# A change to a kernel

A Trainium2 kernel in Tile. Each change is traced through the code before it is run; then its result is given, and at the end why.

## The inputs

From the reference program:

~~~python
kernel_name = 'mk_xattn_seq_d4_seqx_r8_d3ba6f'
~~~

The reference program's inputs, by name, type and shape:

~~~text
x: float32 [32, 64, 256]
ctx_2048: float32 [32, 64, 256]
mask_1x1xSxS2_fc1: float32 [1, 1, 64, 64]
mask_Bx1xSxS2_ff1: float32 [32, 1, 64, 64]
mask_BxS2_bf1: bool [32, 64]
L0_xattn_ln1_s: float32 [256]
L0_xattn_ln1_b: float32 [256]
L0_xattn_w_qkv: float32 [256, 768]
L0_xattn_b_qkv: float32 [768]
L0_xattn_w_ao: float32 [256, 256]
L0_xattn_b_ao: float32 [256]
L0_xattn_ln2_s: float32 [256]
L0_xattn_ln2_b: float32 [256]
L0_xattn_w_q: float32 [256, 256]
L0_xattn_b_q: float32 [256]
L0_xattn_w_kv: float32 [256, 512]
L0_xattn_b_kv: float32 [512]
L0_xattn_w_co: float32 [256, 256]
L0_xattn_b_co: float32 [256]
L0_xattn_ln3_s: float32 [256]
L0_xattn_ln3_b: float32 [256]
L0_xattn_w1: float32 [256, 1024]
L0_xattn_b1: float32 [1024]
L0_xattn_w2: float32 [1024, 256]
L0_xattn_b2: float32 [256]
L1_xattn_ln1_w: float32 [256]
L1_xattn_ln1_b: float32 [256]
L1_xattn_ln2_w: float32 [256]
L1_xattn_ln2_b: float32 [256]
L1_xattn_maa_x: float32 [256]
L1_xattn_maa_w1: float32 [256, 160]
L1_xattn_maa_w2: float32 [5, 32, 256]
L1_xattn_maa_stack: float32 [1, 5, 256]
L1_xattn_time_decay: float32 [256]
L1_xattn_td_w1: float32 [256, 64]
L1_xattn_td_w2: float32 [64, 256]
L1_xattn_u: float32 [32, 8, 1]
L1_xattn_Wr: float32 [256, 256]
L1_xattn_Wk: float32 [256, 256]
L1_xattn_Wv: float32 [256, 256]
L1_xattn_Wg: float32 [256, 256]
L1_xattn_Wo: float32 [256, 256]
L1_xattn_gn_w: float32 [256]
L1_xattn_gn_b: float32 [256]
L1_xattn_ffn_maa_k: float32 [256]
L1_xattn_ffn_maa_r: float32 [256]
L1_xattn_Wfk: float32 [256, 256]
L1_xattn_Wfr: float32 [256, 256]
L1_xattn_Wfv: float32 [256, 256]
L2_xattn_ln1_scale: float32 [256]
L2_xattn_ln1_offset: float32 [256]
L2_xattn_wq1: float32 [256, 2048]
L2_xattn_bq1: float32 [2048]
L2_xattn_wk1: float32 [256, 2048]
L2_xattn_bk1: float32 [2048]
L2_xattn_wv1: float32 [256, 2048]
L2_xattn_bv1: float32 [2048]
L2_xattn_wo1: float32 [2048, 256]
L2_xattn_bo1: float32 [256]
L2_xattn_bias_k1: float32 [1, 1, 16, 128]
L2_xattn_bias_v1: float32 [1, 1, 16, 128]
L2_xattn_ln2_scale: float32 [256]
L2_xattn_ln2_offset: float32 [256]
L2_xattn_wq2: float32 [256, 2048]
L2_xattn_bq2: float32 [2048]
L2_xattn_wk2: float32 [256, 2048]
L2_xattn_bk2: float32 [2048]
L2_xattn_wv2: float32 [256, 2048]
L2_xattn_bv2: float32 [2048]
L2_xattn_wo2: float32 [2048, 256]
L2_xattn_bo2: float32 [256]
L2_xattn_bias_k2: float32 [1, 1, 16, 128]
L2_xattn_bias_v2: float32 [1, 1, 16, 128]
L2_xattn_ln_mlp_scale: float32 [256]
L2_xattn_ln_mlp_offset: float32 [256]
L2_xattn_w_fc1: float32 [256, 1024]
L2_xattn_b_fc1: float32 [1024]
L2_xattn_w_fc2: float32 [1024, 256]
L2_xattn_b_fc2: float32 [256]
L3_xattn_ln1_w: float32 [256]
L3_xattn_ln1_b: float32 [256]
L3_xattn_q_w: float32 [256, 256]
L3_xattn_q_b: float32 [256]
L3_xattn_k_w: float32 [256, 256]
L3_xattn_k_b: float32 [256]
L3_xattn_v_w: float32 [256, 256]
L3_xattn_v_b: float32 [256]
L3_xattn_cproj_w: float32 [256, 256]
L3_xattn_cproj_b: float32 [256]
L3_xattn_ln2_w: float32 [256]
L3_xattn_ln2_b: float32 [256]
L3_xattn_fc_w: float32 [256, 1024]
L3_xattn_fc_b: float32 [1024]
L3_xattn_proj_w: float32 [1024, 256]
L3_xattn_proj_b: float32 [256]
~~~

## The kernel

This version passes the check below.

~~~python
import math
from contextlib import ExitStack
import concourse.bass as bass
import concourse.tile as tile
from concourse import mybir
from concourse._compat import with_exitstack
F32 = mybir.dt.float32
U8 = mybir.dt.uint8
AF = mybir.ActivationFunctionType
ALU = mybir.AluOpType
AX = mybir.AxisListType
P = 128
B, S, D = 32, 64, 256
NT = B * S
G = 4
GT = NT // G
GB = B // G
NC = D // P
EPS = 1e-05
FMAX = 3.4028234663852886e38
WSLOT = 2048
C_ID, C_ONES, C_HB, C_HB8, C_SEL, C_GAT, C_M0, C_M1 = 0, 128, 256, 384, 512, 1536, 2560, 2561
C_N = 2562
VECS = [
    ("L0_xattn_ln1_s", 2), ("L0_xattn_ln1_b", 2), ("L0_xattn_b_qkv", 6), ("L0_xattn_b_ao", 2),
    ("L0_xattn_ln2_s", 2), ("L0_xattn_ln2_b", 2), ("L0_xattn_b_q", 2), ("L0_xattn_b_kv", 4),
    ("L0_xattn_b_co", 2), ("L0_xattn_ln3_s", 2), ("L0_xattn_ln3_b", 2), ("L0_xattn_b1", 8),
    ("L0_xattn_b2", 2),
    ("L1_xattn_ln1_w", 2), ("L1_xattn_ln1_b", 2), ("L1_xattn_ln2_w", 2), ("L1_xattn_ln2_b", 2),
    ("L1_xattn_maa_x", 2), ("L1_xattn_maa_stack", 10), ("L1_xattn_time_decay", 2),
    ("L1_xattn_u", 2), ("L1_xattn_gn_w", 2), ("L1_xattn_gn_b", 2), ("L1_xattn_ffn_maa_k", 2),
    ("L1_xattn_ffn_maa_r", 2),
    ("L2_xattn_ln1_scale", 2), ("L2_xattn_ln1_offset", 2), ("L2_xattn_bq1", 16),
    ("L2_xattn_bk1", 16), ("L2_xattn_bo1", 2), ("L2_xattn_bias_k1", 16), ("L2_xattn_bias_v1", 16),
    ("L2_xattn_ln2_scale", 2), ("L2_xattn_ln2_offset", 2), ("L2_xattn_bq2", 16),
    ("L2_xattn_bk2", 16), ("L2_xattn_bo2", 2), ("L2_xattn_bias_k2", 16), ("L2_xattn_bias_v2", 16),
    ("L2_xattn_ln_mlp_scale", 2), ("L2_xattn_ln_mlp_offset", 2), ("L2_xattn_b_fc1", 8),
    ("L2_xattn_b_fc2", 2),
    ("L3_xattn_ln1_w", 2), ("L3_xattn_ln1_b", 2), ("L3_xattn_q_b", 2), ("L3_xattn_k_b", 2),
    ("L3_xattn_v_b", 2), ("L3_xattn_cproj_b", 2), ("L3_xattn_ln2_w", 2), ("L3_xattn_ln2_b", 2),
    ("L3_xattn_fc_b", 8), ("L3_xattn_proj_b", 2),
]
VAT, _n = {}, 0
for _name, _c in VECS:
    VAT[_name] = _n
    _n += _c
NV = _n
L0A, L0B, L0C, L0D, L1A, L1B, L1C, L2A = 0, 1, 2, 3, 4, 5, 6, 7
L2F1, L2F2, L3A, L3B, L3C, NSLOT = 23, 24, 25, 26, 27, 28
@with_exitstack
def kernel_body(
    ctx: ExitStack,
    tc: tile.TileContext,
    xT: bass.AP,
    cT: bass.AP,
    s0: bass.AP,
    m_self: bass.AP,
    m_cross: bass.AP,
    m_key: bass.AP,
    vecs: bass.AP,
    vrow: bass.AP,
    wts: bass.AP,
    cst: bass.AP,
    out: bass.AP,
    upto: int = 4,
):
    nc = tc.nc
    V, A, PL, PE = nc.vector, nc.scalar, nc.gpsimd, nc.tensor
    cp = ctx.enter_context(tc.tile_pool(name="cp", bufs=1))
    xp = ctx.enter_context(tc.tile_pool(name="xp", bufs=1))
    wp = ctx.enter_context(tc.tile_pool(name="wp", bufs=5))
    lp = ctx.enter_context(tc.tile_pool(name="lp", bufs=2))
    ps1 = ctx.enter_context(tc.tile_pool(name="ps1", bufs=4, space=bass.MemoryType.PSUM))
    ps2 = ctx.enter_context(tc.tile_pool(name="ps2", bufs=2, space=bass.MemoryType.PSUM))
    def bank(name):
        return ps1.tile([P, 512], F32, tag="b1", name=name)
    def banks(name):
        return ps2.tile([P, 2, 512], F32, tag="b2", name=name)
    ct = cp.tile([P, C_N], F32, name="ct")
    nc.sync.dma_start(ct[:, :C_SEL], cst[:, :C_SEL])
    nc.sync.dma_start(ct[:, C_SEL:], cst[:, C_SEL:])
    vt = cp.tile([P, NV], F32, name="vt")
    nc.sync.dma_start(vt, vecs)
    eps = cp.tile([P, 1], F32, name="eps")
    V.memset(eps, EPS)
    ident = ct[:, C_ID : C_ID + P]
    ones = ct[:, C_ONES : C_ONES + P]
    hb = ct[:, C_HB : C_HB + P]
    hb8 = ct[:, C_HB8 : C_HB8 + P]
    m0 = ct[:, C_M0 : C_M0 + 1]
    m1 = ct[:, C_M1 : C_M1 + 1]
    def vec(name, i=0):
        at = VAT[name] + i
        return vt[:, at : at + 1]
    xs, cs = [], []
    for g in range(G):
        xg = xp.tile([P, NC, GT], F32, name=f"x{g}")
        nc.sync.dma_start(xg, xT[:, g])
        xs.append(xg)
        if g == 0:
            w_first = wp.tile([P, WSLOT], F32, tag="w", name="w_first")
            nc.sync.dma_start(w_first, wts[L0A])
    for g in range(G):
        cg = xp.tile([P, NC, GT], F32, name=f"c{g}")
        nc.gpsimd.dma_start(cg, cT[:, g])
        cs.append(cg)
    def slot(i):
        if i == L0A:
            return w_first
        w = wp.tile([P, WSLOT], F32, tag="w", name=f"w{i}")
        nc.sync.dma_start(w, wts[i])
        return w
    def linear(ps, w, at, n, m, y, k=NC, cols=P):
        for kc in range(k):
            o = at + kc * n + m * P
            PE.matmul(ps, w[:, o : o + cols], y[:, kc, :], start=(kc == 0), stop=(kc == k - 1))
    def norm(xg, mat, wname, bname, pool, nm, shared=True, y=None):
        xc = pool.tile([P, NC, GT], F32, tag="n_xc", name=f"xc_{nm}")
        sq = pool.tile([P, NC, GT], F32, tag="n_sq", name=f"sq_{nm}")
        if y is None:
            y = pool.tile([P, NC, GT], F32, tag="n_y", name=f"y_{nm}")
        if shared:
            mp = bank(f"mp_{nm}")
            for c in range(NC):
                PE.matmul(mp, mat, xg[:, c, :], start=(c == 0), stop=(c == NC - 1))
            V.tensor_tensor(xc, xg, mp.unsqueeze(1).to_broadcast([P, NC, GT]), ALU.subtract)
            A.activation(sq, xc, AF.Square)
            vp = bank(f"vp_{nm}")
            for c in range(NC):
                PE.matmul(vp, mat, sq[:, c, :], start=(c == 0), stop=(c == NC - 1))
            rs = pool.tile([P, GT], F32, tag="n_rs", name=f"rs_{nm}")
            A.activation(rs, vp, AF.Sqrt, bias=eps)
            V.reciprocal(rs, rs)
            PL.tensor_tensor(y, xc, rs.unsqueeze(1).to_broadcast([P, NC, GT]), ALU.mult)
        else:
            mp = banks(f"mp_{nm}")
            for c in range(NC):
                PE.matmul(mp[:, c, :], mat, xg[:, c, :], start=True, stop=True)
            V.tensor_tensor(xc, xg, mp, ALU.subtract)
            A.activation(sq, xc, AF.Square)
            vp = banks(f"vp_{nm}")
            for c in range(NC):
                PE.matmul(vp[:, c, :], mat, sq[:, c, :], start=True, stop=True)
            A.activation(sq, vp, AF.Sqrt, bias=eps)
            V.reciprocal(sq, sq)
            PL.tensor_tensor(y, xc, sq, ALU.mult)
        for c in range(NC):
            V.tensor_scalar(y[:, c, :], y[:, c, :], vec(wname, c), vec(bname, c), ALU.mult, ALU.add)
        return y
    def softmax(s, src, n, keys, pool, nm, scale=1.0):
        mx = pool.tile([P, n], F32, tag="sm_mx", name=f"mx_{nm}")
        V.tensor_reduce(mx, src, AX.X, ALU.max)
        mb = mx
        if len(src.shape) == 4:
            mb = mx.rearrange("p (a b) -> p a b", a=src.shape[1])
        to = s
        if len(src.shape) == 4:
            to = s.rearrange("p (a b) k -> p a b k", a=src.shape[1])
        V.tensor_tensor(to, src, mb.unsqueeze(len(mb.shape)).to_broadcast(list(src.shape)), ALU.subtract)
        A.activation(s, s, AF.Exp, scale=scale)
        sm = pool.tile([P, n], F32, tag="sm_sum", name=f"sm_{nm}")
        V.tensor_reduce(sm, s, AX.X, ALU.add)
        V.reciprocal(sm, sm)
        return sm
    def transposed(p, pool, nm):
        tp = bank(f"tp_{nm}")
        for bp in range(4):
            PE.transpose(tp[:, bp * P : (bp + 1) * P], p[:, 2 * bp : 2 * bp + 2, :], ident)
        pt = pool.tile([P, 4, P], F32, tag="pt", name=f"pt_{nm}")
        A.copy(pt.rearrange("p a b -> p (a b)"), tp)
        return pt
    def attn16(g, yq, ykv, wq, wk, wv, bq, bk, bv, masked, pool, nm):
        qb = pool.tile([P, NC, GB, 2, S], F32, tag="qb", name=f"qb_{nm}")
        kT = pool.tile([P, NC, GT], F32, tag="kT", name=f"kT_{nm}")
        v = pool.tile([P, 4, D], F32, tag="v", name=f"v_{nm}")
        oT = pool.tile([P, NC, GT], F32, tag="oT", name=f"oT_{nm}")
        for c in range(NC):
            qp = bank(f"qp_{nm}_{c}")
            linear(qp, wq[0], wq[1], wq[2], wq[3] + c, yq)
            qv = qp.rearrange("p (b q) -> p b q", b=GB)
            V.tensor_scalar(qb[:, c, :, 0, :], qv, bq[c], m0, ALU.add, ALU.mult)
            V.tensor_scalar(qb[:, c, :, 1, :], qv, bq[c], m1, ALU.add, ALU.mult)
            kp = bank(f"kp_{nm}_{c}")
            linear(kp, wk[0], wk[1], wk[2], wk[3] + c, ykv)
            A.activation(kT[:, c, :], kp, AF.Identity, bias=bk[c])
        for h in range(2):
            vp = bank(f"vp_{nm}_{h}")
            for i in range(2):
                bp = 2 * h + i
                for kc in range(NC):
                    o = wv[1] + kc * wv[2] + wv[3] * P
                    PE.matmul(
                        vp[:, i * D : (i + 1) * D], ykv[:, kc, bp * P : (bp + 1) * P],
                        wv[0][:, o : o + D], start=(kc == 0), stop=(kc == NC - 1),
                    )
            A.copy(v[:, 2 * h : 2 * h + 2, :].rearrange("p a d -> p (a d)"), vp)
        for c in range(NC):
            pv = banks(f"pv_{nm}_{c}")
            for r in range(4):
                pr = 4 * c + r
                rows = slice(32 * r, 32 * r + 32)
                sp = bank(f"sp_{nm}_{pr}")
                for b in range(GB):
                    PE.matmul(
                        sp[:, b * S : (b + 1) * S], qb[rows, c, b, :, :],
                        kT[rows, c, b * S : (b + 1) * S], start=True, stop=True,
                    )
                s = pool.tile([P, GB, S], F32, tag="s", name=f"s_{nm}_{pr}", bufs=4)
                masked(s, sp.rearrange("p (b k) -> p b k", b=GB))
                rc = softmax(s, s, GB, S, pool, f"{nm}_{pr}")
                PL.tensor_tensor(s, s, rc.unsqueeze(2).to_broadcast([P, GB, S]), ALU.mult)
                pt = transposed(s, pool, f"{nm}_{pr}")
                for b2 in range(2):
                    half = slice(64 * b2, 64 * b2 + 64)
                    for bp in range(4):
                        PE.matmul(
                            pv[rows, b2, bp * P : (bp + 1) * P], v[half, bp, 32 * pr : 32 * pr + 32],
                            pt[half, bp, :], start=True, stop=True,
                        )
            pvv = pv.rearrange("p a (b h q) -> p (a b) h q", h=2, q=S)
            t = pool.tile([P, GB, S], F32, tag="ot", name=f"ot_{nm}_{c}")
            V.tensor_scalar(t, pvv[:, :, 0, :], m0, bv[c], ALU.mult, ALU.add)
            ov = oT[:, c, :].rearrange("p (b a q) -> p b a q", a=2, q=S)
            for b2 in range(2):
                V.scalar_tensor_tensor(
                    ov[:, :, b2, :], pvv[:, 4 * b2 : 4 * b2 + 4, 1, :], m1,
                    t[:, 4 * b2 : 4 * b2 + 4, :], ALU.mult, ALU.add,
                )
        return oT
    def add_linear(xg, w, at, n, y, k, bias, nm):
        for m in range(NC):
            ps = bank(f"al_{nm}_{m}")
            linear(ps, w, at, n, m, y, k)
            if bias is None:
                V.tensor_tensor(xg[:, m, :], ps, xg[:, m, :], ALU.add)
            else:
                V.scalar_tensor_tensor(xg[:, m, :], ps, bias[m], xg[:, m, :], ALU.add, ALU.add)
    def mlp(xg, y, w1, w2, b1, b2, func, pool, nm):
        h = pool.tile([P, 8, GT], F32, tag="hm", name=f"hm_{nm}", bufs=1)
        for m in range(8):
            ps = bank(f"h_{nm}_{m}")
            linear(ps, w1, 0, 1024, m, y)
            A.activation(h[:, m, :], ps, func, bias=vec(b1, m))
        add_linear(xg, w2, 0, D, h, 8, [vec(b2, 0), vec(b2, 1)], nm)
    def cols(name, at=0):
        return [vec(name, at), vec(name, at + 1)]
    with ExitStack() as st:
        kp0 = st.enter_context(tc.tile_pool(name="kp0", bufs=1))
        p0 = st.enter_context(tc.tile_pool(name="p0", bufs=2))
        ms = kp0.tile([P, S], F32, name="ms")
        mc = kp0.tile([P, B, S], F32, name="mc")
        for h in range(2):
            nc.scalar.dma_start(ms[64 * h : 64 * h + 64, :], m_self)
            nc.gpsimd.dma_start(mc[64 * h : 64 * h + 64, :, :], m_cross)
        ns = kp0.tile([P, S], F32, name="ns")
        V.tensor_scalar(ns, ms, 10000.0, -10000.0, ALU.mult, ALU.add)
        V.tensor_scalar_mul(ms, ms, 0.25)
        ncr = kp0.tile([P, B, S], F32, name="ncr")
        V.tensor_scalar(ncr, mc, 10000.0, -10000.0, ALU.mult, ALU.add)
        V.tensor_scalar_mul(mc, mc, 0.25)
        wa, wb, wc, wd = slot(L0A), slot(L0B), slot(L0C), slot(L0D)
        for g in range(G):
            xg = xs[g]
            def mask_self(s, sp):
                V.tensor_tensor(s, sp, ms.unsqueeze(1).to_broadcast([P, GB, S]), ALU.mult)
                PL.tensor_tensor(s, s, ns.unsqueeze(1).to_broadcast([P, GB, S]), ALU.add)
            def mask_cross(s, sp, g=g):
                V.tensor_tensor(s, sp, mc[:, g * GB : (g + 1) * GB, :], ALU.mult)
                PL.tensor_tensor(s, s, ncr[:, g * GB : (g + 1) * GB, :], ALU.add)
            y = norm(xg, ones, "L0_xattn_ln1_s", "L0_xattn_ln1_b", lp, f"a{g}")
            bn = "L0_xattn_b_qkv"
            o = attn16(
                g, y, y, (wa, 0, 768, 0), (wa, 0, 768, 2), (wa, 0, 768, 4),
                cols(bn, 0), cols(bn, 2), cols(bn, 4), mask_self, p0, f"a{g}",
            )
            add_linear(xg, wa, 1536, D, o, NC, cols("L0_xattn_b_ao"), f"a{g}")
            y = norm(xg, ones, "L0_xattn_ln2_s", "L0_xattn_ln2_b", lp, f"b{g}")
            bn = "L0_xattn_b_kv"
            o = attn16(
                g, y, cs[g], (wb, 0, D, 0), (wb, 512, 512, 0), (wb, 512, 512, 2),
                cols("L0_xattn_b_q"), cols(bn, 0), cols(bn, 2), mask_cross, p0, f"b{g}",
            )
            add_linear(xg, wb, 1536, D, o, NC, cols("L0_xattn_b_co"), f"b{g}")
            y = norm(xg, ones, "L0_xattn_ln3_s", "L0_xattn_ln3_b", lp, f"c{g}")
            mlp(xg, y, wc, wd, "L0_xattn_b1", "L0_xattn_b2", AF.Gelu_apprx_tanh, p0, f"c{g}")
    if upto < 2:
        for g in range(G):
            nc.sync.dma_start(out[:, g], xs[g])
        return
    def bt(ap):
        return ap.rearrange("p (b t) -> p b t", b=GB)
    def cbt(ap):
        return ap.rearrange("p c (b t) -> p (c b) t", b=GB)
    def shift(sx, xa, cg, t):
        sv, xv = cbt(sx), cbt(xa)
        PL.tensor_tensor(sv[:, :, 1:], xv[:, :, :-1], xv[:, :, 1:], ALU.subtract)
        PL.tensor_tensor(sv[:, :, 0:1], cbt(cg)[:, :, t : t + 1], xv[:, :, 0:1], ALU.subtract)
    with tc.tile_pool(name="k1", bufs=1) as k1, tc.tile_pool(name="p1", bufs=1) as p1:
        s0t = k1.tile([P, NC, 8, B], F32, name="s0t")
        nc.scalar.dma_start(s0t, s0)
        wa, wb, wc = slot(L1A), slot(L1B), slot(L1C)
        for g in range(G):
            xg, cg = xs[g], cs[g]
            def big(tag, bufs=1, g=g):
                return p1.tile([P, NC, GT], F32, tag=tag, name=f"{tag}_{g}", bufs=bufs)
            xa = norm(xg, ones, "L1_xattn_ln1_w", "L1_xattn_ln1_b", lp, f"d{g}")
            sx = big("sx", 2)
            shift(sx, xa, cg, 1)
            xx = big("xm", 3)
            for c in range(NC):
                V.scalar_tensor_tensor(
                    xx[:, c, :], sx[:, c, :], vec("L1_xattn_maa_x", c), xa[:, c, :], ALU.mult, ALU.add
                )
            t5 = p1.tile([P, GT], F32, tag="t5", name=f"t5_{g}", bufs=2)
            t5b = p1.tile([32, GT], F32, tag="t5b", name=f"t5b_{g}", bufs=2)
            ps = bank(f"t5p_{g}")
            linear(ps, wa, 0, 160, 0, xx)
            A.activation(t5, ps, AF.Tanh)
            ps = bank(f"t5bp_{g}")
            linear(ps[:32, :], wa, 0, 160, 1, xx, cols=32)
            A.activation(t5b, ps[:32, :], AF.Tanh)
            def mixed(f, g=g, t5=t5, t5b=t5b, sx=sx, xa=xa):
                xm = p1.tile([P, NC, GT], F32, tag="xm", name=f"xm_{g}_{f}", bufs=3)
                for c in range(NC):
                    mp = bank(f"mp_{g}_{f}_{c}")
                    if f < 4:
                        rows = slice(32 * f, 32 * f + 32)
                        PE.matmul(mp, wa[rows, 448 + c * P : 448 + (c + 1) * P], t5[rows, :], start=True, stop=True)
                    else:
                        PE.matmul(mp, wa[:32, 704 + c * P : 704 + (c + 1) * P], t5b, start=True, stop=True)
                    V.scalar_tensor_tensor(
                        xm[:, c, :], mp, vec("L1_xattn_maa_stack", 2 * f + c), sx[:, c, :], ALU.add, ALU.mult
                    )
                PL.tensor_tensor(xm, xm, xa, ALU.add)
                return xm
            xw = mixed(1)
            dw = p1.tile([64, GT], F32, tag="dw", name=f"dw_{g}")
            ps = bank(f"dwp_{g}")
            linear(ps[:64, :], wa, 320, 64, 0, xw, cols=64)
            A.activation(dw, ps[:64, :], AF.Tanh)
            ws = big("ws")
            PL.memset(cbt(ws)[:, :, 0:1], 0.0)
            for c in range(NC):
                ps = bank(f"wp_{g}_{c}")
                PE.matmul(ps, wa[:64, 960 + c * P : 960 + (c + 1) * P], dw, start=True, stop=True)
                e = p1.tile([P, GT], F32, tag="e", name=f"e_{g}_{c}")
                A.activation(e, ps, AF.Exp, bias=vec("L1_xattn_time_decay", c))
                A.activation(bt(ws[:, c, :])[:, :, 1:], bt(e)[:, :, :-1], AF.Exp, scale=-1.0)
            k, v, r, gt = big("k"), big("v"), big("r"), big("gt")
            xk = mixed(0)
            for c in range(NC):
                ps = bank(f"kp1_{g}_{c}")
                linear(ps, wb, 0, D, c, xk)
                A.copy(k[:, c, :], ps)
            xv = mixed(2)
            for c in range(NC):
                ps = bank(f"vp1_{g}_{c}")
                linear(ps, wb, 512, D, c, xv)
                A.copy(v[:, c, :], ps)
            xr = mixed(3)
            for c in range(NC):
                ps = bank(f"rp1_{g}_{c}")
                linear(ps, wb, 1024, D, c, xr)
                A.copy(r[:, c, :], ps)
            xgt = mixed(4)
            for c in range(NC):
                ps = bank(f"gp1_{g}_{c}")
                linear(ps, wb, 1536, D, c, xgt)
                A.activation(gt[:, c, :], ps, AF.Silu)
            yo = big("yo")
            for c in range(NC):
                op = bank(f"op_{g}_{c}")
                for j in range(8):
                    vj = bank(f"vj_{g}_{c}_{j}")
                    PE.matmul(vj, ct[:, C_SEL + j * P : C_SEL + (j + 1) * P], v[:, c, :], start=True, stop=True)
                    a = p1.tile([P, GT], F32, tag="a", name=f"a_{g}_{c}_{j}", bufs=3)
                    PL.tensor_copy(bt(a)[:, :, 0:1], s0t[:, c, j, g * GB : (g + 1) * GB].unsqueeze(2))
                    V.tensor_tensor(
                        bt(a)[:, :, 1:], bt(vj)[:, :, :-1], bt(k[:, c, :])[:, :, :-1], ALU.mult
                    )
                    V.tensor_tensor_scan(a, ws[:, c, :], a, 0.0, ALU.mult, ALU.add)
                    PL.tensor_tensor(a, a, r[:, c, :], ALU.mult)
                    PE.matmul(op, ct[:, C_GAT + j * P : C_GAT + (j + 1) * P], a, start=(j == 0), stop=(j == 7))
                ruk = p1.tile([P, GT], F32, tag="ruk", name=f"ruk_{g}_{c}", bufs=2)
                V.scalar_tensor_tensor(ruk, r[:, c, :], vec("L1_xattn_u", c), k[:, c, :], ALU.mult, ALU.mult)
                bp = bank(f"bp_{g}_{c}")
                PE.matmul(bp, hb, ruk, start=True, stop=True)
                V.tensor_tensor(yo[:, c, :], bp, v[:, c, :], ALU.mult)
                V.tensor_tensor(yo[:, c, :], op, yo[:, c, :], ALU.add)
            og = norm(yo, hb8, "L1_xattn_gn_w", "L1_xattn_gn_b", lp, f"gn{g}", shared=False)
            PL.tensor_tensor(og, og, gt, ALU.mult)
            add_linear(xg, wc, 0, D, og, NC, None, f"d{g}")
            xa = norm(xg, ones, "L1_xattn_ln2_w", "L1_xattn_ln2_b", lp, f"e{g}")
            sx = big("sx", 2)
            shift(sx, xa, cg, 0)
            xk, xr = big("xm", 3), big("xm", 3)
            for c in range(NC):
                V.scalar_tensor_tensor(
                    xk[:, c, :], sx[:, c, :], vec("L1_xattn_ffn_maa_k", c), xa[:, c, :], ALU.mult, ALU.add
                )
                V.scalar_tensor_tensor(
                    xr[:, c, :], sx[:, c, :], vec("L1_xattn_ffn_maa_r", c), xa[:, c, :], ALU.mult, ALU.add
                )
            kk, rr = big("k"), big("r")
            for c in range(NC):
                ps = bank(f"kk_{g}_{c}")
                linear(ps, wc, 512, D, c, xk)
                A.activation(kk[:, c, :], ps, AF.Relu)
                ps = bank(f"rr_{g}_{c}")
                linear(ps, wc, 1024, D, c, xr)
                A.activation(rr[:, c, :], ps, AF.Sigmoid)
            PL.tensor_tensor(kk, kk, kk, ALU.mult)
            for c in range(NC):
                ps = bank(f"kv_{g}_{c}")
                linear(ps, wc, 1536, D, c, kk)
                V.tensor_tensor(rr[:, c, :], ps, rr[:, c, :], ALU.mult)
            PL.tensor_tensor(xg, xg, rr, ALU.add)
    if upto < 3:
        for g in range(G):
            nc.sync.dma_start(out[:, g], xs[g])
        return
    def bias_attn(a, qd, g, h, wqk, wvo, vb, pool):
        nm = f"{a}{qd}{g}"
        v = pool.tile([P, 4, 512], F32, tag="v2", name=f"v2_{nm}")
        for bp in range(4):
            ps = bank(f"v2p_{nm}_{bp}")
            for kc in range(NC):
                PE.matmul(
                    ps, cs[g][:, kc, bp * P : (bp + 1) * P], wvo[:, 512 * kc : 512 * kc + 512],
                    start=(kc == 0), stop=(kc == NC - 1),
                )
            V.tensor_tensor(v[:, bp, :], ps, vb, ALU.add)
        o = pool.tile([P, 4, GT], F32, tag="o2", name=f"o2_{nm}")
        for pp in range(2):
            q = pool.tile([P, 2, GT], F32, tag="q2", name=f"q2_{nm}_{pp}")
            k = pool.tile([P, 2, GB, S + 1], F32, tag="k2", name=f"k2_{nm}_{pp}")
            for h2 in range(2):
                hd = 4 * qd + 2 * pp + h2
                ps = bank(f"q2p_{nm}_{pp}_{h2}")
                linear(ps, wqk, 0, 512, 2 * pp + h2, h)
                A.activation(q[:, h2, :], ps, AF.Identity, bias=vec(f"L2_xattn_bq{a}", hd))
                ps = bank(f"k2p_{nm}_{pp}_{h2}")
                linear(ps, wqk, 1024, 512, 2 * pp + h2, cs[g])
                V.tensor_scalar_add(k[:, h2, :, :S], bt(ps), vec(f"L2_xattn_bk{a}", hd))
                PL.tensor_copy(
                    k[:, h2, :, S : S + 1],
                    vec(f"L2_xattn_bias_k{a}", hd).unsqueeze(1).to_broadcast([P, GB, 1]),
                )
            sp = banks(f"s2p_{nm}_{pp}")
            for b in range(GB):
                for h2 in range(2):
                    PE.matmul(
                        sp[64 * h2 : 64 * h2 + 64, b // 4, (b % 4) * (S + 1) : (b % 4 + 1) * (S + 1)],
                        q[:, h2, b * S : (b + 1) * S], k[:, h2, b, :], start=True, stop=True,
                    )
            s = pool.tile([P, GB, S + 1], F32, tag="s2", name=f"s2_{nm}_{pp}")
            src = sp[:, :, : 4 * (S + 1)].rearrange("p a (b k) -> p a b k", k=S + 1)
            rc = softmax(s, src, GB, S + 1, pool, f"{nm}_{pp}", scale=1.0 / math.sqrt(128.0))
            pn = pool.tile([P, GB, S], F32, tag="pn", name=f"pn_{nm}_{pp}")
            PL.tensor_tensor(pn, s[:, :, :S], rc.unsqueeze(2).to_broadcast([P, GB, S]), ALU.mult)
            pt = transposed(pn, pool, f"{nm}_{pp}")
            pv = [bank(f"pv2_{nm}_{pp}_{b2}") for b2 in range(2)]
            for h2 in range(2):
                hc = slice((2 * pp + h2) * P, (2 * pp + h2 + 1) * P)
                for bp in range(4):
                    for b2 in range(2):
                        half = slice(64 * b2, 64 * b2 + 64)
                        at = h2 * 256 + bp * S
                        PE.matmul(
                            pv[b2][:, at : at + S], v[half, bp, hc], pt[half, bp, h2 * S : (h2 + 1) * S],
                            start=True, stop=True,
                        )
            for h2 in range(2):
                hd = 4 * qd + 2 * pp + h2
                ov = o[:, 2 * pp + h2, :].rearrange("p (b a q) -> p b a q", a=2, q=S)
                bv = vec(f"L2_xattn_bias_v{a}", hd)
                src = [t[:, h2 * 256 : h2 * 256 + 256].rearrange("p (b q) -> p b q", q=S) for t in pv]
                A.activation(ov[:, :, 0, :], src[0], AF.Identity, bias=bv)
                V.tensor_scalar_add(ov[:, :, 1, :], src[1], bv)
        bo = cols(f"L2_xattn_bo{a}") if qd == 0 else None
        add_linear(xs[g], wvo, 1024, D, o, 4, bo, f"o2{nm}")
    for a in (1, 2):
        with tc.tile_pool(name=f"k2{a}", bufs=1) as k2, tc.tile_pool(name=f"p2{a}", bufs=2) as p2:
            hs = []
            for g in range(G):
                h = k2.tile([P, NC, GT], F32, name=f"h{a}{g}")
                norm(xs[g], ones, f"L2_xattn_ln{a}_scale", f"L2_xattn_ln{a}_offset", lp, f"f{a}{g}", y=h)
                hs.append(h)
            for qd in range(4):
                wqk = slot(L2A + 8 * (a - 1) + 2 * qd)
                wvo = slot(L2A + 8 * (a - 1) + 2 * qd + 1)
                at = slice(512 * qd, 512 * qd + 512)
                vb = p2.tile([P, 512], F32, tag="vb", name=f"vb_{a}_{qd}")
                vs = p2.tile([P, 512], F32, tag="vs", name=f"vs_{a}_{qd}")
                nc.sync.dma_start(vb, vrow[a - 1, 0:1, at].to_broadcast([P, 512]))
                nc.sync.dma_start(vs, vrow[a - 1, 1:2, at].to_broadcast([P, 512]))
                PL.tensor_tensor(vb, vb, vs, ALU.subtract)
                for g in range(G):
                    bias_attn(a, qd, g, hs[g], wqk, wvo, vb, p2)
    with tc.tile_pool(name="p2m", bufs=2) as p2:
        wa, wb = slot(L2F1), slot(L2F2)
        for g in range(G):
            y = norm(xs[g], ones, "L2_xattn_ln_mlp_scale", "L2_xattn_ln_mlp_offset", lp, f"h{g}")
            mlp(xs[g], y, wa, wb, "L2_xattn_b_fc1", "L2_xattn_b_fc2", AF.Gelu, p2, f"h{g}")
    if upto < 4:
        for g in range(G):
            nc.sync.dma_start(out[:, g], xs[g])
        return
    with tc.tile_pool(name="k3", bufs=1) as k3, tc.tile_pool(name="p3", bufs=2) as p3:
        mu = k3.tile([P, NT], U8, name="mu")
        nc.scalar.dma_start(mu, m_key.to_broadcast([P, NT]))
        mk = k3.tile([P, B, S], F32, name="mk")
        V.tensor_scalar(mk.rearrange("p b k -> p (b k)"), mu, 1.0, FMAX, ALU.subtract, ALU.mult)
        wa, wb, wc = slot(L3A), slot(L3B), slot(L3C)
        for g in range(G):
            xg = xs[g]
            def mask_keys(s, sp, g=g):
                V.scalar_tensor_tensor(s, sp, 0.25, mk[:, g * GB : (g + 1) * GB, :], ALU.mult, ALU.add)
            y = norm(xg, ones, "L3_xattn_ln1_w", "L3_xattn_ln1_b", lp, f"i{g}")
            o = attn16(
                g, y, cs[g], (wa, 0, D, 0), (wa, 512, D, 0), (wa, 1024, D, 0),
                cols("L3_xattn_q_b"), cols("L3_xattn_k_b"), cols("L3_xattn_v_b"), mask_keys, p3, f"i{g}",
            )
            add_linear(xg, wa, 1536, D, o, NC, cols("L3_xattn_cproj_b"), f"i{g}")
            y = norm(xg, ones, "L3_xattn_ln2_w", "L3_xattn_ln2_b", lp, f"j{g}")
            mlp(xg, y, wb, wc, "L3_xattn_fc_b", "L3_xattn_proj_b", AF.Gelu_apprx_tanh, p3, f"j{g}")
            nc.sync.dma_start(out[:, g], xg)
def _constants():
    import numpy as np
    c = np.zeros((P, C_N), np.float32)
    i = np.arange(P)
    head = i // 8
    same = head[:, None] == head[None, :]
    c[:, C_ID : C_ID + P] = np.eye(P)
    c[:, C_ONES : C_ONES + P] = 1.0 / D
    c[:, C_HB : C_HB + P] = same
    c[:, C_HB8 : C_HB8 + P] = same / 8.0
    for j in range(8):
        sel = same & ((i % 8) == j)[:, None]
        c[:, C_SEL + j * P : C_SEL + (j + 1) * P] = sel
        c[:, C_GAT + j * P : C_GAT + (j + 1) * P] = sel.T
    c[:, C_M0] = (i // 16) % 2 == 0
    c[:, C_M1] = (i // 16) % 2 == 1
    return c
def _layout(inputs):
    import numpy as np
    f = {k: np.asarray(v) for k, v in inputs.items()}
    def rows(w):
        return w.reshape(-1, P, w.shape[1]).transpose(1, 0, 2).reshape(P, -1)
    def tall(w):
        return np.concatenate([w, np.zeros((P - w.shape[0], w.shape[1]), w.dtype)], 0)
    def slot(*parts):
        w = np.concatenate(parts, 1)
        return np.concatenate([w, np.zeros((P, WSLOT - w.shape[1]), w.dtype)], 1)
    l0 = {k[9:]: v for k, v in f.items() if k.startswith("L0_xattn_")}
    l1 = {k[9:]: v for k, v in f.items() if k.startswith("L1_xattn_")}
    l2 = {k[9:]: v for k, v in f.items() if k.startswith("L2_xattn_")}
    l3 = {k[9:]: v for k, v in f.items() if k.startswith("L3_xattn_")}
    w2 = l1["maa_w2"]
    slots = [
        slot(rows(l0["w_qkv"]), rows(l0["w_ao"])),
        slot(rows(l0["w_q"]), rows(l0["w_kv"]), rows(l0["w_co"])),
        slot(rows(l0["w1"])),
        slot(rows(l0["w2"])),
        slot(rows(l1["maa_w1"]), rows(l1["td_w1"]), w2[:4].reshape(P, D), tall(w2[4]), tall(l1["td_w2"])),
        slot(*(rows(l1[n].T) for n in ("Wk", "Wv", "Wr", "Wg"))),
        slot(*(rows(l1[n].T) for n in ("Wo", "Wfk", "Wfr", "Wfv"))),
    ]
    for a in "12":
        for q in range(4):
            at = slice(512 * q, 512 * q + 512)
            slots.append(slot(rows(l2["wq" + a][:, at]), rows(l2["wk" + a][:, at])))
            slots.append(slot(rows(l2["wv" + a][:, at]), rows(l2["wo" + a][at])))
    slots += [
        slot(rows(l2["w_fc1"])),
        slot(rows(l2["w_fc2"])),
        slot(*(rows(l3[n]) for n in ("q_w", "k_w", "v_w", "cproj_w"))),
        slot(rows(l3["fc_w"])),
        slot(rows(l3["proj_w"])),
    ]
    def feature_major(x):
        return x.reshape(G, GT, NC, P).transpose(3, 0, 2, 1)
    ctx = f["ctx_2048"]
    arrays = {
        "xT": feature_major(f["x"]),
        "cT": feature_major(ctx),
        "s0": ctx[:, 2:10].reshape(B, NC, P, 8).transpose(2, 1, 3, 0),
        "m_self": f["mask_1x1xSxS2_fc1"].reshape(S, S),
        "m_cross": f["mask_Bx1xSxS2_ff1"].reshape(B, S, S).transpose(1, 0, 2),
        "m_key": np.ascontiguousarray(f["mask_BxS2_bf1"]).view(np.uint8).reshape(1, NT),
        "vecs": np.concatenate([f[n].reshape(-1, P).T for n, _ in VECS], 1),
        "vrow": np.stack([np.stack([l2[f"b{v}"].reshape(-1), l2[f"bias_v{a}"].reshape(-1)]) for a, v in (("1", "v1"), ("2", "v2"))]),
        "wts": np.stack(slots),
        "cst": _constants(),
    }
    return {k: np.ascontiguousarray(v) for k, v in arrays.items()}
def build(arrays, upto=4):
    import concourse.bacc as bacc
    nc = bacc.Bacc("TRN2", target_bir_lowering=False, num_devices=1)
    args = [
        nc.dram_tensor(f"in_{n}", a.shape, mybir.dt.from_np(a.dtype), kind="ExternalInput").ap()
        for n, a in arrays.items()
    ]
    args.append(nc.dram_tensor("out_0", (P, G, NC, GT), F32, kind="ExternalOutput").ap())
    with tile.TileContext(nc) as tc:
        kernel_body(tc, *args, upto=upto)
    return nc
def kernel(**inputs):
    from concourse.bass_utils import run_bass_kernel_spmd
    arrays = _layout(inputs)
    nc = build(arrays)
    r = run_bass_kernel_spmd(nc, [{f"in_{n}": a for n, a in arrays.items()}], core_ids=[0])
    got = r.results[0]["out_0"]
    return got.transpose(1, 3, 2, 0).reshape(B, S, D)
~~~

## The check

Each version is built for the chip and then run in the instruction-level simulator with its race detector on. The run must end, and the outputs must be finite and agree with the reference within bounds. A version can fail by a data race, a semaphore race, a deadlock, NaN or inf, wrong values, a read of memory that it has not written, or a refusal by the build. The simulator fills memory that was never written with NaN and refuses most reads of bytes that still belong to an earlier tile. Tile gives a tile its slot at its first write; tiles of one tag take their slots in the order in which the code first writes them, while other ready work may be reordered; a deadlock over slots is found when the kernel is built.

## Change 1, to the kernel above

~~~diff
--- before.py
+++ after.py
@@ -162,6 +162,16 @@
         V.tensor_reduce(sm, s, AX.X, ALU.add)
         V.reciprocal(sm, sm)
         return sm
+    def interleave(parts, lag, most=2):
+        parts, going, turn = list(parts), [], lag
+        while parts or going:
+            if parts and len(going) < most and (turn >= lag or not going):
+                going.append(parts.pop(0))
+                turn = 0
+            turn += 1
+            for p in list(going):
+                if next(p, True):
+                    going.remove(p)
     def transposed(p, pool, nm):
         tp = bank(f"tp_{nm}")
         for bp in range(4):
@@ -183,6 +193,7 @@
             kp = bank(f"kp_{nm}_{c}")
             linear(kp, wk[0], wk[1], wk[2], wk[3] + c, ykv)
             A.activation(kT[:, c, :], kp, AF.Identity, bias=bk[c])
+            yield
         for h in range(2):
             vp = bank(f"vp_{nm}_{h}")
             for i in range(2):
@@ -194,29 +205,31 @@
                         wv[0][:, o : o + D], start=(kc == 0), stop=(kc == NC - 1),
                     )
             A.copy(v[:, 2 * h : 2 * h + 2, :].rearrange("p a d -> p (a d)"), vp)
-        for c in range(NC):
-            pv = banks(f"pv_{nm}_{c}")
-            for r in range(4):
-                pr = 4 * c + r
-                rows = slice(32 * r, 32 * r + 32)
-                sp = bank(f"sp_{nm}_{pr}")
-                for b in range(GB):
+        yield
+        def weights(pr):
+            c, rows = pr // 4, slice(32 * (pr % 4), 32 * (pr % 4) + 32)
+            sp = bank(f"sp_{nm}_{pr}")
+            for b in range(GB):
+                PE.matmul(
+                    sp[:, b * S : (b + 1) * S], qb[rows, c, b, :, :],
+                    kT[rows, c, b * S : (b + 1) * S], start=True, stop=True,
+                )
+            s = pool.tile([P, GB, S], F32, tag="s", name=f"s_{nm}_{pr}", bufs=6)
+            masked(s, sp.rearrange("p (b k) -> p b k", b=GB))
+            rc = softmax(s, s, GB, S, pool, f"{nm}_{pr}")
+            PL.tensor_tensor(s, s, rc.unsqueeze(2).to_broadcast([P, GB, S]), ALU.mult)
+            return s
+        def gathered(pr, s, pv):
+            rows = slice(32 * (pr % 4), 32 * (pr % 4) + 32)
+            pt = transposed(s, pool, f"{nm}_{pr}")
+            for b2 in range(2):
+                half = slice(64 * b2, 64 * b2 + 64)
+                for bp in range(4):
                     PE.matmul(
-                        sp[:, b * S : (b + 1) * S], qb[rows, c, b, :, :],
-                        kT[rows, c, b * S : (b + 1) * S], start=True, stop=True,
+                        pv[rows, b2, bp * P : (bp + 1) * P], v[half, bp, 32 * pr : 32 * pr + 32],
+                        pt[half, bp, :], start=True, stop=True,
                     )
-                s = pool.tile([P, GB, S], F32, tag="s", name=f"s_{nm}_{pr}", bufs=4)
-                masked(s, sp.rearrange("p (b k) -> p b k", b=GB))
-                rc = softmax(s, s, GB, S, pool, f"{nm}_{pr}")
-                PL.tensor_tensor(s, s, rc.unsqueeze(2).to_broadcast([P, GB, S]), ALU.mult)
-                pt = transposed(s, pool, f"{nm}_{pr}")
-                for b2 in range(2):
-                    half = slice(64 * b2, 64 * b2 + 64)
-                    for bp in range(4):
-                        PE.matmul(
-                            pv[rows, b2, bp * P : (bp + 1) * P], v[half, bp, 32 * pr : 32 * pr + 32],
-                            pt[half, bp, :], start=True, stop=True,
-                        )
+        def own(c, pv):
             pvv = pv.rearrange("p a (b h q) -> p (a b) h q", h=2, q=S)
             t = pool.tile([P, GB, S], F32, tag="ot", name=f"ot_{nm}_{c}")
             V.tensor_scalar(t, pvv[:, :, 0, :], m0, bv[c], ALU.mult, ALU.add)
@@ -226,6 +239,17 @@
                     ov[:, :, b2, :], pvv[:, 4 * b2 : 4 * b2 + 4, 1, :], m1,
                     t[:, 4 * b2 : 4 * b2 + 4, :], ALU.mult, ALU.add,
                 )
+        ahead = [weights(0), weights(1)]
+        yield
+        for pr in range(8):
+            if pr + 2 < 8:
+                ahead.append(weights(pr + 2))
+            if pr % 4 == 0:
+                pv = banks(f"pv_{nm}_{pr}")
+            gathered(pr, ahead.pop(0), pv)
+            if pr % 4 == 3:
+                own(pr // 4, pv)
+            yield
         return oT
     def add_linear(xg, w, at, n, y, k, bias, nm):
         for m in range(NC):
@@ -241,6 +265,8 @@
             ps = bank(f"h_{nm}_{m}")
             linear(ps, w1, 0, 1024, m, y)
             A.activation(h[:, m, :], ps, func, bias=vec(b1, m))
+            if m % 2:
+                yield
         add_linear(xg, w2, 0, D, h, 8, [vec(b2, 0), vec(b2, 1)], nm)
     def cols(name, at=0):
         return [vec(name, at), vec(name, at + 1)]
@@ -259,30 +285,33 @@
         V.tensor_scalar(ncr, mc, 10000.0, -10000.0, ALU.mult, ALU.add)
         V.tensor_scalar_mul(mc, mc, 0.25)
         wa, wb, wc, wd = slot(L0A), slot(L0B), slot(L0C), slot(L0D)
-        for g in range(G):
+        def layer0(g):
             xg = xs[g]
             def mask_self(s, sp):
                 V.tensor_tensor(s, sp, ms.unsqueeze(1).to_broadcast([P, GB, S]), ALU.mult)
                 PL.tensor_tensor(s, s, ns.unsqueeze(1).to_broadcast([P, GB, S]), ALU.add)
-            def mask_cross(s, sp, g=g):
+            def mask_cross(s, sp):
                 V.tensor_tensor(s, sp, mc[:, g * GB : (g + 1) * GB, :], ALU.mult)
                 PL.tensor_tensor(s, s, ncr[:, g * GB : (g + 1) * GB, :], ALU.add)
             y = norm(xg, ones, "L0_xattn_ln1_s", "L0_xattn_ln1_b", lp, f"a{g}")
             bn = "L0_xattn_b_qkv"
-            o = attn16(
+            o = yield from attn16(
                 g, y, y, (wa, 0, 768, 0), (wa, 0, 768, 2), (wa, 0, 768, 4),
                 cols(bn, 0), cols(bn, 2), cols(bn, 4), mask_self, p0, f"a{g}",
             )
             add_linear(xg, wa, 1536, D, o, NC, cols("L0_xattn_b_ao"), f"a{g}")
+            yield
             y = norm(xg, ones, "L0_xattn_ln2_s", "L0_xattn_ln2_b", lp, f"b{g}")
             bn = "L0_xattn_b_kv"
-            o = attn16(
+            o = yield from attn16(
                 g, y, cs[g], (wb, 0, D, 0), (wb, 512, 512, 0), (wb, 512, 512, 2),
                 cols("L0_xattn_b_q"), cols(bn, 0), cols(bn, 2), mask_cross, p0, f"b{g}",
             )
             add_linear(xg, wb, 1536, D, o, NC, cols("L0_xattn_b_co"), f"b{g}")
+            yield
             y = norm(xg, ones, "L0_xattn_ln3_s", "L0_xattn_ln3_b", lp, f"c{g}")
-            mlp(xg, y, wc, wd, "L0_xattn_b1", "L0_xattn_b2", AF.Gelu_apprx_tanh, p0, f"c{g}")
+            yield from mlp(xg, y, wc, wd, "L0_xattn_b1", "L0_xattn_b2", AF.Gelu_apprx_tanh, p0, f"c{g}")
+        interleave([layer0(g) for g in range(G)], 14)
     if upto < 2:
         for g in range(G):
             nc.sync.dma_start(out[:, g], xs[g])
@@ -299,9 +328,9 @@
         s0t = k1.tile([P, NC, 8, B], F32, name="s0t")
         nc.scalar.dma_start(s0t, s0)
         wa, wb, wc = slot(L1A), slot(L1B), slot(L1C)
-        for g in range(G):
+        def layer1(g):
             xg, cg = xs[g], cs[g]
-            def big(tag, bufs=1, g=g):
+            def big(tag, bufs=1):
                 return p1.tile([P, NC, GT], F32, tag=tag, name=f"{tag}_{g}", bufs=bufs)
             xa = norm(xg, ones, "L1_xattn_ln1_w", "L1_xattn_ln1_b", lp, f"d{g}")
             sx = big("sx", 2)
@@ -319,7 +348,7 @@
             ps = bank(f"t5bp_{g}")
             linear(ps[:32, :], wa, 0, 160, 1, xx, cols=32)
             A.activation(t5b, ps[:32, :], AF.Tanh)
-            def mixed(f, g=g, t5=t5, t5b=t5b, sx=sx, xa=xa):
+            def mixed(f):
                 xm = p1.tile([P, NC, GT], F32, tag="xm", name=f"xm_{g}_{f}", bufs=3)
                 for c in range(NC):
                     mp = bank(f"mp_{g}_{f}_{c}")
@@ -333,6 +362,7 @@
                     )
                 PL.tensor_tensor(xm, xm, xa, ALU.add)
                 return xm
+            yield
             xw = mixed(1)
             dw = p1.tile([64, GT], F32, tag="dw", name=f"dw_{g}")
             ps = bank(f"dwp_{g}")
@@ -347,26 +377,31 @@
                 A.activation(e, ps, AF.Exp, bias=vec("L1_xattn_time_decay", c))
                 A.activation(bt(ws[:, c, :])[:, :, 1:], bt(e)[:, :, :-1], AF.Exp, scale=-1.0)
             k, v, r, gt = big("k"), big("v"), big("r"), big("gt")
+            yield
             xk = mixed(0)
             for c in range(NC):
                 ps = bank(f"kp1_{g}_{c}")
                 linear(ps, wb, 0, D, c, xk)
                 A.copy(k[:, c, :], ps)
+            yield
             xv = mixed(2)
             for c in range(NC):
                 ps = bank(f"vp1_{g}_{c}")
                 linear(ps, wb, 512, D, c, xv)
                 A.copy(v[:, c, :], ps)
+            yield
             xr = mixed(3)
             for c in range(NC):
                 ps = bank(f"rp1_{g}_{c}")
                 linear(ps, wb, 1024, D, c, xr)
                 A.copy(r[:, c, :], ps)
+            yield
             xgt = mixed(4)
             for c in range(NC):
                 ps = bank(f"gp1_{g}_{c}")
                 linear(ps, wb, 1536, D, c, xgt)
                 A.activation(gt[:, c, :], ps, AF.Silu)
+            yield
             yo = big("yo")
             for c in range(NC):
                 op = bank(f"op_{g}_{c}")
@@ -381,6 +416,7 @@
                     V.tensor_tensor_scan(a, ws[:, c, :], a, 0.0, ALU.mult, ALU.add)
                     PL.tensor_tensor(a, a, r[:, c, :], ALU.mult)
                     PE.matmul(op, ct[:, C_GAT + j * P : C_GAT + (j + 1) * P], a, start=(j == 0), stop=(j == 7))
+                    yield
                 ruk = p1.tile([P, GT], F32, tag="ruk", name=f"ruk_{g}_{c}", bufs=2)
                 V.scalar_tensor_tensor(ruk, r[:, c, :], vec("L1_xattn_u", c), k[:, c, :], ALU.mult, ALU.mult)
                 bp = bank(f"bp_{g}_{c}")
@@ -390,6 +426,7 @@
             og = norm(yo, hb8, "L1_xattn_gn_w", "L1_xattn_gn_b", lp, f"gn{g}", shared=False)
             PL.tensor_tensor(og, og, gt, ALU.mult)
             add_linear(xg, wc, 0, D, og, NC, None, f"d{g}")
+            yield
             xa = norm(xg, ones, "L1_xattn_ln2_w", "L1_xattn_ln2_b", lp, f"e{g}")
             sx = big("sx", 2)
             shift(sx, xa, cg, 0)
@@ -401,6 +438,7 @@
                 V.scalar_tensor_tensor(
                     xr[:, c, :], sx[:, c, :], vec("L1_xattn_ffn_maa_r", c), xa[:, c, :], ALU.mult, ALU.add
                 )
+            yield
             kk, rr = big("k"), big("r")
             for c in range(NC):
                 ps = bank(f"kk_{g}_{c}")
@@ -415,6 +453,7 @@
                 linear(ps, wc, 1536, D, c, kk)
                 V.tensor_tensor(rr[:, c, :], ps, rr[:, c, :], ALU.mult)
             PL.tensor_tensor(xg, xg, rr, ALU.add)
+        interleave([layer1(g) for g in range(G)], 12)
     if upto < 3:
         for g in range(G):
             nc.sync.dma_start(out[:, g], xs[g])
@@ -501,7 +540,8 @@
         wa, wb = slot(L2F1), slot(L2F2)
         for g in range(G):
             y = norm(xs[g], ones, "L2_xattn_ln_mlp_scale", "L2_xattn_ln_mlp_offset", lp, f"h{g}")
-            mlp(xs[g], y, wa, wb, "L2_xattn_b_fc1", "L2_xattn_b_fc2", AF.Gelu, p2, f"h{g}")
+            for _ in mlp(xs[g], y, wa, wb, "L2_xattn_b_fc1", "L2_xattn_b_fc2", AF.Gelu, p2, f"h{g}"):
+                pass
     if upto < 4:
         for g in range(G):
             nc.sync.dma_start(out[:, g], xs[g])
@@ -512,19 +552,21 @@
         mk = k3.tile([P, B, S], F32, name="mk")
         V.tensor_scalar(mk.rearrange("p b k -> p (b k)"), mu, 1.0, FMAX, ALU.subtract, ALU.mult)
         wa, wb, wc = slot(L3A), slot(L3B), slot(L3C)
-        for g in range(G):
+        def layer3(g):
             xg = xs[g]
-            def mask_keys(s, sp, g=g):
+            def mask_keys(s, sp):
                 V.scalar_tensor_tensor(s, sp, 0.25, mk[:, g * GB : (g + 1) * GB, :], ALU.mult, ALU.add)
             y = norm(xg, ones, "L3_xattn_ln1_w", "L3_xattn_ln1_b", lp, f"i{g}")
-            o = attn16(
+            o = yield from attn16(
                 g, y, cs[g], (wa, 0, D, 0), (wa, 512, D, 0), (wa, 1024, D, 0),
                 cols("L3_xattn_q_b"), cols("L3_xattn_k_b"), cols("L3_xattn_v_b"), mask_keys, p3, f"i{g}",
             )
             add_linear(xg, wa, 1536, D, o, NC, cols("L3_xattn_cproj_b"), f"i{g}")
+            yield
             y = norm(xg, ones, "L3_xattn_ln2_w", "L3_xattn_ln2_b", lp, f"j{g}")
-            mlp(xg, y, wb, wc, "L3_xattn_fc_b", "L3_xattn_proj_b", AF.Gelu_apprx_tanh, p3, f"j{g}")
+            yield from mlp(xg, y, wb, wc, "L3_xattn_fc_b", "L3_xattn_proj_b", AF.Gelu_apprx_tanh, p3, f"j{g}")
             nc.sync.dma_start(out[:, g], xg)
+        interleave([layer3(g) for g in range(G)], 8)
 def _constants():
     import numpy as np
     c = np.zeros((P, C_N), np.float32)
~~~

### Trace

1. Hunks in order.
- `interleave` is new. It steps up to two generators in turn and starts the next one `lag` rounds after the last.
- `attn16` becomes a generator. It is split into `weights`, `gathered` and `own`; tag `s` goes from 4 to 6 bufs, and two weights run ahead.
- `mlp` yields after odd `m`.
- Layer 0 becomes `layer0(g)`, run with lag 14 on pools p0 and lp and on PSUM tags b1 (4 banks) and b2 (2 tiles of 2 banks).
- Layer 1 becomes `layer1(g)`, lag 12, over p1 (bufs=1 by default). The `g=g` default on `big` and the defaults on `mixed` are dropped. Yields are added, one of them inside the `j` loop.
- The layer 2 MLP is drained by a `for` loop.
- Layer 3 becomes `layer3(g)`, lag 8.

2. `interleave` by hand. `turn = lag`, so part 0 starts in round 1 and `turn` becomes 0, then 1. After round 12 with lag 12, `turn` is 12, so round 13 adds part 1. In that round part 0 runs segment 13, then part 1 runs segment 1. A bare `yield` gives None, which is false; a finished generator gives True and is removed. The scheduling is sound, and `yield from` hands back `oT`. The closures read locals of their own generator call, so dropping `g=g` mixes nothing up.

3. Does layer 0 fit in SBUF? Bytes per partition, rounded to 32:
- cp 10272 + 1024 + 32 = 11328; xp 32768; wp 40960; lp 6×4096 + 2×2048 = 28672.
- kp0 256 + 256 + 8192 + 8192 = 16896.
- p0: qb 16384, kT 8192, v 8192, oT 8192, s 6×2048 = 12288, mx and sum 128, pt 4096, ot 4096, hm 16384, together 77952.

The total is 208576, below about 208 KiB, the usable size the Trainium skill gives in its SBUF page. It fits. PSUM is unchanged at 4 + 2×2 = 8 banks.

4. Does `attn16` keep its values? `ahead` holds weights 0 and 1. At pr=0 it appends 2 and pops 0; at pr=5 it appends 7; pr=6 and pr=7 only pop. `pv` is new at pr=0 and pr=4, and `own(0, pv)` and `own(1, pv)` follow pr=3 and pr=7. Every quadrant `rows` of both banks is written before `own` reads it. `c = pr // 4` gives the old rows and channels.

5. Can layer 0 block on slots? Each group holds at most three `s` tiles (pr, pr+1, pr+2), and two groups hold six, against `bufs=6`. Each group holds one `pv`, against two b2 tiles. Segments: attention a takes 1–12, its projection 13, attention b 14–25, its projection 26, the MLP 27–31. Group 1 starts in round 15, one segment into group 0's attention b. `qb_a1` therefore needs only `qb_a0` gone, and that one is finished. `hm` (bufs=1) is used by group 0 in rounds 27–31 and by group 1 from round 41. A bank `sp` waits only for an `s` slot, and six cover that. No cycle is found here.

6. Layer 1 segments, counted at the yields:
- 1: norm, sx, xx, t5.
- 2: xw, dw, ws.
- 3: k. 4: v. 5: r. 6: gt.
- 7–14: `c=0`, j=0..7.
- 15–22: `c=1`, j=0..7, with the `ruk` of c=0 at the head of 15.
- 23: `ruk` of c=1, group norm, projection.
- 24 and 25: FFN.

With lag 12, group 1 runs segment n in round n+12, after group 0's segment n+12. So group 1's segment 2 is in round 14 and its segment 3 in round 15, while group 0 is still in its `j` loops.

7. Question: what happens to the single-buffered tags there? `ws = big("ws")` has one slot. `ws_0` is read by `V.tensor_tensor_scan(a, ws[:, c, :], a, ...)` until c=1, j=7, in group 0's segment 22. So `PL.memset(cbt(ws)[:, :, 0:1], 0.0)` for `ws_1`, its first write, must await round-22 work. Likewise `k_0` is read by the `ruk` of c=1 in segment 23, so `A.copy(k[:, c, :], ps)` for `k_1` must await that. Waiting alone is harmless; the PSUM tiles feeding those writes need checking.

8. Banks of b1 (four slots), followed in code order from round 14.
- Round 14, group 1: `wp_1_0` goes to `e_1_0`, freeing its bank. `e` has one slot, and `e_1_0` is read by the activation into `ws_1`, which is blocked. `e_1_1` therefore cannot be written, and `wp_1_1` keeps its bank. Besides `op_0_0`, which is read in round 15, one is held.
- Round 15, group 0 segment 15: `bp_0_0` comes and goes. `op_0_1` is written by the gather matmul of j=0 and stays open until `stop=(j == 7)` and the read after it. `vj_0_1_0` comes before it and frees once the multiply has read it. Two are held.
- Round 15, group 1 segment 3: the two `mp` banks of `mixed(0)` come and go. Then `kp1_1_0` and `kp1_1_1` are written, and each is read only by `A.copy` into `k_1`, which is blocked. Four are held.
- Round 16, group 0 segment 16: `vj_0_1_1` asks for a b1 slot, and there is none.

9. Detail on step 8: `vj_0_1_0` is actually written before `op_0_1`, because the matmul on `op` comes after the scan. Both precede group 1's segment 3 in code, so the holdings before `vj_0_1_1` stand: `wp_1_1`, `op_0_1`, `kp1_1_0`, `kp1_1_1`.

10. Can any of the four let go?
- `op_0_1` needs j=1..7, hence `vj_0_1_1`.
- `wp_1_1` needs `e_1_1`, then `e_1_0` read into `ws_1`, then `ws_0` released, hence the scans of j=1..7.
- `kp1_1_0` and `kp1_1_1` need `k_0` released, hence the `ruk` of segment 23.

Could `ruk_0_1` be pulled ahead? It reads only `r`, the vector and `k_0`, and `ruk` has two slots, so it has no data dependence on the scans. `k_0`, however, is also read by the multiply `bt(vj)[:, :, :-1], bt(k[:, c, :])` for every j of c=1, which needs `vj_0_1_1`. That closes the escape.

Could `vj_0_1_1` take a bank before `kp1_1_1`? Tiles of one tag are first written in code order, and `kp1_1_1` comes first. The cycle is complete.

11. Remaining places. The layer 2 MLP drain only consumes the yields. Layer 3 has no `mask` or tag outside the pattern of step 5 apart from lag 8, and it lies behind the block. In layer 1 the `v`, `r` and `gt` copies add the same kind of hold in later rounds.

12. Weighing: values, space and layer 0 order hold up. The layer 1 slot cycle depends on tag order and single buffers rather than on timing, so it is met on every schedule. The forecast is that the build finds a deadlock over the b1 banks, with `vj_0_1_1` waiting on `op_0_1`, `wp_1_1` and the two `kp1` tiles.

Verdict before the run: it deadlocks (chance of passing: 4 in 100).

### Result

The version deadlocked.

~~~text
DeadlockException: Deadlock detected!
Tile ws_1_3448 (needed by I-3449, InstMemset from kernel.py::372) is waiting for a slot of tag 'ws' of pool 'p1' (bufs=1); all of that tag's slots are held by ws_0_3256.
Tile w9_5415 (needed by I-5416, InstDMACopy from kernel.py::111) is waiting for a slot of tag 'w' of pool 'wp' (bufs=5); all of that tag's slots are held by w4_3204, w5_3206, w6_3208, w7_4678, w8_4680.
Tile e_1_1_3457 (needed by I-3458, InstActivation from kernel.py::377) is waiting for a slot of tag 'e' of pool 'p1' (bufs=1); all of that tag's slots are held by e_1_0_3452.
Tile a_0_1_4_3569 (needed by I-3570, InstTensorCopy from kernel.py::412) is waiting for a slot of tag 'a' of pool 'p1' (bufs=3); all of that tag's slots are held by a_0_1_1_3497, a_0_1_2_3521, a_0_1_3_3545.
Tile k_1_3460 (needed by I-3490, InstTensorCopy from kernel.py::385) is waiting for a slot of tag 'k' of pool 'p1' (bufs=1); all of that tag's slots are held by k_0_3268.
Tile vj_0_1_1_3495 (needed by I-3496, InstMatmult from kernel.py::410) is waiting for a slot of tag 'b1' of pool 'ps1' (bufs=4); all of that tag's slots are held by kp1_1_0_3487, kp1_1_1_3491, op_0_1_3470, wp_1_1_3455.
If the tiles on a line above must be live at the same time, raise bufs= for their tag or give some of them another tag.
  line 653, in kernel: nc = build(arrays)
  line 647, in build: with tile.TileContext(nc) as tc:
~~~

## Trying a fix

Steps 7 to 10 found it: one-slot tags leave `ws_1` behind `ws_0` and `k_1` behind `k_0`, so `wp_1_1`, `kp1_1_0`, `kp1_1_1` and `op_0_1` hold all four b1 banks. Second slots are needed for `ws`, `k`, `v`, `r` and `gt`, which both groups keep.

~~~diff
--- before.py
+++ after.py
@@ -369,5 +369,5 @@
             linear(ps[:64, :], wa, 320, 64, 0, xw, cols=64)
             A.activation(dw, ps[:64, :], AF.Tanh)
-            ws = big("ws")
+            ws = big("ws", 2)
             PL.memset(cbt(ws)[:, :, 0:1], 0.0)
             for c in range(NC):
@@ -377,5 +377,5 @@
                 A.activation(e, ps, AF.Exp, bias=vec("L1_xattn_time_decay", c))
                 A.activation(bt(ws[:, c, :])[:, :, 1:], bt(e)[:, :, :-1], AF.Exp, scale=-1.0)
-            k, v, r, gt = big("k"), big("v"), big("r"), big("gt")
+            k, v, r, gt = big("k", 2), big("v", 2), big("r", 2), big("gt", 2)
             yield
             xk = mixed(0)
@@ -440,5 +440,5 @@
                 )
             yield
-            kk, rr = big("k"), big("r")
+            kk, rr = big("k", 2), big("r", 2)
             for c in range(NC):
                 ps = bank(f"kk_{g}_{c}")
~~~

In code order no tag now exceeds its slots: `kk_0` in round 25 joins only `k_1`; `yo_0` ends in round 23 before `yo_1` starts in 27; two `op` banks leave two for temporaries. Layer 1 grows by 5×4096 from 183360 to 203840 bytes, below about 208 KiB. Groups 2 and 3 start in rounds 26 and 38 and fit likewise. A race hidden behind the deadlock is the remaining risk, and it looks small. Chance of passing: 92 in 100.

The patched version passed the check.

The build finds no deadlock and the values agree, though the patched version was not run on a chip. The patch cures the fault and keeps `interleave` at lag 12. It gives up 5×4096 = 20480 bytes per partition and no overlap. `yo`, `e` and `dw` keep one slot, which the printed order of segments allows. No run tested the second slots of `v`, `r` and `gt` apart from those of `ws` and `k`.

## Why change 1 failed

The rule comes from the statement of Tile under "The check": a tile gets its slot at its first write, and tiles of one tag are first written in code order, so a blocked copy keeps its PSUM bank and a later tile of that tag cannot be served first. The original loop finished group g before coding g+1, which protected the single slots. With `most=2`, group 2 starts only after group 0 ends, so two slots are enough for tiles that live through the `j` loops.

On a chip. The build stops while the instructions are being ordered, so no program exists and nothing reaches a chip.

The trace in hindsight. Step 8 decided it: its holders and its waiting tile are those of the message's b1 line, and step 7's `ws` and `k` waits are printed too. Step 9 rightly put `vj_0_1_0` before `op_0_1`, and step 10's escape through `ruk_0_1` is closed by the multiplies that read `k_0`. Recounted and holding: 208576 bytes for layer 0, the 31 and 25 segments, group 1's start in rounds 15 and 13. The patched version passes with the layer 0 and layer 3 interleaving unchanged, which bears out step 5, and step 11 as far as layers 2 and 3 go.

To carry over. When two loop bodies are interleaved in code order, list every tag whose slots are all still held by the earlier body when the later one first writes a tile of it. Then count the slots that the blocked work keeps, here PSUM banks, against those that the earlier body needs to finish.
